# A change to a kernel

A Trainium2 kernel in raw Bass. Each change is traced through the code before it is run; then its result is given, and at the end why.

## The inputs

From the reference program:

~~~python
kernel_name = 'mk_decoder_preln_d1_seqx_r4_7cb0f6'
~~~

The reference program's inputs, by name, type and shape:

~~~text
x: float32 [2, 1024, 256]
ctx_768: float32 [2, 77, 192]
L0_attn_Wq: float32 [256, 256]
L0_attn_bq: float32 [256]
L0_attn_Wk: float32 [256, 256]
L0_attn_bk: float32 [256]
L0_attn_Wv: float32 [256, 256]
L0_attn_bv: float32 [256]
L0_attn_Wo: float32 [256, 256]
L0_attn_bo: float32 [256]
L0_attn_Wrf: float32 [1, 16, 16, 64]
L0_xattn_Wq: float32 [256, 256]
L0_xattn_bq: float32 [256]
L0_xattn_Wk: float32 [192, 256]
L0_xattn_bk: float32 [256]
L0_xattn_Wv: float32 [192, 256]
L0_xattn_bv: float32 [256]
L0_xattn_Wo: float32 [256, 256]
L0_xattn_bo: float32 [256]
L0_ffn_w_q: float32 [256, 512]
L0_ffn_w_k: float32 [256, 512]
L0_ffn_w_gate: float32 [256, 64]
L0_ffn_value_experts: float32 [8, 8, 256, 64]
L0_ffn_output_experts: float32 [8, 8, 64, 256]
~~~

## The kernel

This version passes the check below. Parts that the changes do not touch are left out, as marked.

~~~python
import concourse.bass as bass
from concourse import mybir
from contextlib import ExitStack
def decoder_layer(nc: bass.Bass, d, out: bass.AP):
    fp32 = mybir.dt.float32
    fp32r = mybir.dt.float32r
    bf16 = mybir.dt.bfloat16
    u32 = mybir.dt.uint32
    ALU = mybir.AluOpType
    ACT = mybir.ActivationFunctionType
    AX = mybir.AxisListType
    ACROSS_MAX = bass.bass_isa.ReduceOp.max
    P = 128
    B, S, D = d["x"].shape
    TT = S // P
    CH = 512
    NC = S // CH
    TC = CH // P
    DA = D // P
    HALF = P // 2
    H1, HD1, NF = 16, 16, 64
    V1W = HD1 + 1
    PAIRS1 = H1 // 2
    WIN = 3 * 2 * V1W
    EPS_LN = 1e-5
    H2, HD2 = 8, 32
    DCP, SKV = d["ctxT"].shape[0], d["ctxT"].shape[2] // B
    V2W = HD2 + 1
    K2 = H2 * SKV
    K2C = -(-K2 // P)
    K2L = K2 - (K2C - 1) * P
    FIRST2 = [c * P // SKV for c in range(K2C)]
    HEADS2 = [(min((c + 1) * P, K2) - 1) // SKV + 1 - FIRST2[c] for c in range(K2C)]
    WIDE2 = max(HEADS2) * V2W
    SCALE2 = float(HD2) ** -0.5
    H3, HD3, E3 = 8, 64, 8
    PAIRS3 = H3 // 2
    SCALE3 = float(HD3) ** -0.5
    HK = H3 * HD3
    G = H3 * E3
    BLOCKS = [(c, j) for c in range(NC) for j in range(TC * (c + 1))]
    NB = len(BLOCKS)
    NEP = E3 * PAIRS3
    RING = 4
    LAG = 2
    SLOTS = 2
    AHEAD = 3
    ctx = ExitStack()
    with ctx:
        def sb(name, shape, dt=fp32):
            return ctx.enter_context(nc.sbuf_tensor(name, shape, dt))
        X = sb("X", [P, B, TT, D])
        WkT, WqT, WvT, WoT = (sb(n, [P, DA, D]) for n in ("WkT", "WqT", "WvT", "WoT"))
        W0 = sb("W0", [P, DA, H1 // DA * NF])
        W2q, W2o = sb("W2q", [P, DA, D]), sb("W2o", [P, DA, D])
        Wg = sb("Wg", [P, DA, 96])
        expert = sb("expert", [P, 4 * D])
        expert_hi, expert_lo = (sb(n, [P, SLOTS, 4 * D], fp32r) for n in ("expert_hi", "expert_lo"))
        W3_hi, W3_lo = (sb(n, [P, 2, DA, HK], fp32r) for n in ("W3_hi", "W3_lo"))
        wide_hi, wide_lo = (sb(n, [P, DA, S], fp32r) for n in ("wide_hi", "wide_lo"))
        cols = sb("cols", [P, 8])
        rows = sb("rows", [P, 3, D])
        const = sb("const", [P, 2 * P + 96 + G + E3])
        ident = const[:, 0:P]
        eps_blk = const[:, P:2 * P]
        head_of = const[:, 2 * P:2 * P + 96]
        pick_f = const[:, 2 * P + 96:2 * P + 96 + G]
        iota_e = const[:, 2 * P + 96 + G:]
        ident_b = sb("ident_b", [P, P], bf16)
        neg = sb("neg", [P, 2, P], bf16)
        kblk = sb("kblk", [P, B, DA, 4 * SKV])
        vblk = sb("vblk", [P, B, K2C, WIDE2])
        xT = sb("xT", [P, DA, S])
        xn = sb("xn", [P, 2, D])
        st = sb("st", [P, 2, 6])
        mv = sb("mv", [P, 2, 2])
        ve = sb("ve", [P, 2, 1])
        minus_half = sb("minus_half", [P, 1])
        rstd = sb("rstd", [P, 2, 1])
        top = sb("top", [P, 2, H1])
        rc = sb("rc", [P, 2, H1])
        N1_at = lambda k: min(max(0, k - 1), PAIRS1 - 3) * 2 * V1W
        REGION = 15960
        region = sb("region", [P, REGION])
        at = [0]
        def view(words):
            v = region[:, at[0]:at[0] + words]
            at[0] += words
            assert at[0] <= REGION, at
            return v
        W2k = view(2 * D)[0:DCP].rearrange("p (i n) -> p i n", i=2)
        W2v = view(2 * D)[0:DCP].rearrange("p (i n) -> p i n", i=2)
        ctxT = view(2 * B * SKV)[0:DCP].rearrange("p (i n) -> p i n", i=2)
        v2 = expert[0:SKV, 0:B * H2 * V2W].rearrange("p (b h w) -> p b h w", b=B, h=H2)
        bv2 = view(D)
        neg_f = view(2 * P).rearrange("p (i s) -> p i s", i=2)
        at[0] = 0
        E1 = view(TT * H1 * NF).rearrange("p (t n) -> p t n", t=TT)
        kqT = view(DA * S).rearrange("p (a s) -> p a s", a=DA)
        phi_all = view(2 * H1 * NF)
        phi = phi_all.rearrange("p (i n) -> p i n", i=2)
        kk = phi_all.rearrange("p (a s) -> p a s", a=DA)
        V1_all = view((TT - 1) * H1 * V1W + (PAIRS1 - 1) * 2 * V1W + WIN)
        V1 = V1_all[:, 0:TT * H1 * V1W].rearrange("p (t h w) -> p t h w", t=TT, h=H1)
        mk_all = view(TT * H1)
        mk = mk_all.rearrange("p (t h) -> p t h", t=TT)
        ak_all = view(TT * H1)
        ak = ak_all.rearrange("p (t h) -> p t h", t=TT)
        ak_top = view(H1)
        k_max = view(H1)
        N1w = view(PAIRS1 * WIN).rearrange("p (k w) -> p k w", k=PAIRS1)
        at[0] = 0
        cx = view(2 * D).rearrange("p (i n) -> p i n", i=2)
        cxT = view(2 * DA * P).rearrange("p (i a s) -> p i a s", i=2, a=DA)
        phT = view(2 * H1 * NF).rearrange("p (i n) -> p i n", i=2)
        at[0] = 0
        V3 = view(TT * PAIRS3 * 3 * HD3).rearrange("p (t a k) -> p t a k", t=TT, a=PAIRS3)
        V3_heads = V3.rearrange("p t a (i k) -> p t a i k", i=3)[:, :, :, 0:3:2, :]
        V3_ones = V3[:, :, :, HD3:2 * HD3]
        oT = view(PAIRS3 * S).rearrange("p (a s) -> p a s", a=PAIRS3)
        shared = at[0]
        PT = view(RING * CH).rearrange("p (n s) -> p n s", n=RING)
        after = at[0]
        at[0] = shared
        g3, gw, one = (view(TT * G).rearrange("p (t h e) -> p t h e", t=TT, h=H3) for _ in range(3))
        gidx = view(TT * H3).rearrange("p (t h) -> p t h", t=TT)
        at[0] = after
        raw = view(2 * S).rearrange("p (i s) -> p i s", i=2)
        MO = 4
        mo = raw.rearrange("p i (k s) -> p (i k) s", s=CH)
        mo_hi, mo_lo = (v.rearrange("p a (k s) -> p (a k) s", s=CH) for v in (wide_hi[:, :, :], wide_lo[:, :, :]))
        hot = view(TT * G).rearrange("p (t h e) -> p t h e", t=TT, h=H3)
        gtop = view(TT * H3).rearrange("p (t h) -> p t h", t=TT)
        mx = view(2 * NB).rearrange("p (i n) -> p i n", i=2)
        rden = view(S)
        kst, kx, qq, qx = ([sb(f"{n}{i}", [P, S], fp32r) for i in range(2)]
                           for n in ("kst", "kx", "qq", "qx"))
        picks = lambda e: (kst[0], kst[1], qq[0], qq[1])[e // 2][:, e % 2 * HK:(e % 2 + 1) * HK]
        gT = sb("gT", [P, S], fp32r)
        ps = ctx.enter_context(nc.psum_tensor("ps", [P, 8, CH], fp32))
        PER = dict(
            var_ready=3 * TT, rstd_ready=3 * TT, xn_ready=3 * TT, xnT_ps=3 * TT, xT_ready=3 * TT, bias_added=2 * TT,
            k_ps=2 * NC, k_sb=2 * NC, q_ps=2 * NC, q_sb=2 * NC, v_ps=TT, v_sb=TT, kk_sb=1, kk_ps=1,
            fk_ps=TT, fk_sub=TT, e_ready=TT, ak_top_ready=1, k_max_ready=1, ak_ready=1, w_ready=1, wv_ready=1,
            n_ps=2, n_blk=2 * PAIRS1, za_ps=1, n_ready=3,
            f_ps=2 * TT, f_sub=2 * TT, f_exp=2 * TT, fT_ps=2 * TT, fT_sb=2 * TT,
            num_ps=2 * TT, cx_ready=2 * TT, cxT_ps=2 * TT, cxT_sb=2 * TT, y_ps=2 * TT,
            q2_ps=2 * NC, q2_sb=2 * NC,
            gate_ps=NC, gate_exp=NC, g_ready=NC, gT_ps=1, gT_a=1, gT_v=1,
            val_ps=TT * E3, val_a=TT, val_v=TT * (E3 - 1), v3_ready=TT + 1, picks_ready=E3,
            qk_ps=PAIRS3 * 2 * NC, qk_sb=PAIRS3 * 2 * NC, qq_ready=2 * H3, kst_ready=2 * H3, qx_ready=H3, kx_ready=H3, o_sb=2 * H3 * NC,
            s_ps=H3 * NB, s_max=H3 * NB, tile_max=H3, mxT_ps=H3, m_row=H3,
            st_ps=H3 * NB, pt_ready=H3 * NB, av_used=H3 * NB, oT_ready=PAIRS3 * NC - 1 + TC,
            mask_ps=NC * NEP, mo_ready=NC * NEP, mo_hi_ready=NC * NEP, mo_lo_ready=NC * NEP,
            x_lo=TT, windows_clear=1, piece_hi=2 * E3, piece_lo=2 * E3, mo_used=NC * NEP, out_ready=TC,
        )
        sem = {n: ctx.enter_context(nc.semaphore(n)) for n in PER}
        single = ("const_in", "cols_in", "rows_in", "kv_in", "x_first", "x_second", "x_next", "w_a", "w_b", "w_c", "v2_placed", "stored",
                  "cleared", "w3_hi", "w3_lo", "blocks_clear", "casts", "c2k_ps", "c2v_ps", "c2k_sb", "c2v_sb", "dve_step")
        const_in, cols_in, rows_in, kv_in, x_first, x_second, x_next, w_a, w_b, w_c, v2_placed, stored, \
            cleared, w3_hi, w3_lo, blocks_clear, casts, c2k_ps, c2v_ps, c2k_sb, c2v_sb, dve_step = (
                ctx.enter_context(nc.semaphore(n)) for n in single)
        expert_in = ctx.enter_context(nc.semaphore("expert_in"))
        block = ctx.enter_context(nc.Block())
        def until(eng, name, b, k):
            if b * PER[name] + k > 0:
                eng.wait_ge(sem[name], b * PER[name] + k)
        SETUP = 7
        LOADS_KV, LOADS_A, LOADS_B = 5, 4, 4
        N1_RUNS = [(0, 1, 0), (1, PAIRS1 - 1, 2 * V1W), (PAIRS1 - 1, PAIRS1, 4 * V1W)]
        PIECES = 2 * E3
        V2_RUNS = [(h, max(h * SKV, c * P), min((h + 1) * SKV, (c + 1) * P), c)
                   for c in range(K2C) for h in range(FIRST2[c], FIRST2[c] + HEADS2[c])]
        NEXT_PIECE_AT = {(q - E3 - 1) * PAIRS3 * NC + 2: q for q in range(E3 + SLOTS, PIECES)}
        QUERIES_AT = {3: (0,), 4: (1,), 7: (2, 3)}
        OFFSET = (0, 10)
        VALUES_AT = OFFSET[1] + TT + 2
        LAST = VALUES_AT + TT
        GATES_AT, GATE_BANK = (VALUES_AT + 1, VALUES_AT + 4), (6, 5)
        SCORES = [(t, c) for t in range(TT) for c in range(t // TC + 1)]
        SCORES_AT = {3: (0, 1, 2), 4: (3, 4), 5: (5, 6), 6: (7, 8), 7: (9, 10), 8: (11,)}
        MAX_ROW_AT, MASKS_AT = 9, 9
        PROJECT_AT = (3, 5, 7, 10)
        SUM_BANK = (3, 7)
        MAX_BANKS = 3
        max_bank = lambda h, m: ((4, 5, 7) if h == 0 else (0, 1, 2))[m % MAX_BANKS]
        PROJECT_FIRST, SCORES_FIRST = 4 * TT, 5 * TT + 4
        ENDS = [sum(TC * (k + 1) for k in range(c + 1)) for c in range(NC)]
        def due(s, lag):
            return [(a, s - OFFSET[a] - lag) for a in range(2) if 0 <= s - OFFSET[a] - lag < TT]
        def piece_used(eng, b, q):
            if q < E3:
                until(eng, "val_ps", b, (q + 1) * TT)
            else:
                until(eng, "mo_used", b, (q - E3 + 1) * PAIRS3 * NC)
        @block.sync
        def _(sp):
            xv = d["x"].rearrange("b (t p) e -> b p t e", p=P)
            ov = out.rearrange("b (t p) e -> b p t e", p=P)
            sp.dma_start(X[:, 0, 0:TC, :], xv[0, :, 0:TC, :]).then_inc(x_first, 16)
            sp.dma_start(const[:, :], d["const"]).then_inc(const_in, 16)
            sp.dma_start(X[:, 0, TC:TT, :], xv[0, :, TC:TT, :]).then_inc(x_second, 16)
            sp.dma_start(rows[:, :, :], d["rows"]).then_inc(rows_in, 16)
            for w, n in ((W2k, "W2k"), (W2v, "W2v"), (ctxT, "ctxT"), (bv2, "bv2"), (neg_f, "neg_f")):
                sp.dma_start(w, d[n]).then_inc(kv_in, 16)
            sp.dma_start(cols[:, :], d["cols"]).then_inc(cols_in, 16)
            for w, n in ((WkT, "WkT"), (WqT, "WqT"), (WvT, "WvT"), (W0, "W0")):
                sp.dma_start(w[:, :, :], d[n]).then_inc(w_a, 16)
            for w, n in ((WoT, "WoT"), (W2q, "W2q"), (W2o, "W2o"), (Wg, "Wg")):
                sp.dma_start(w[:, :, :], d[n]).then_inc(w_b, 16)
            sp.dma_start(X[:, 1, :, :], xv[1]).then_inc(x_next, 16)
            sp.wait_ge(blocks_clear, 2)
            sp.wait_ge(c2v_sb, B)
            for bb in range(B):
                for h, r0, r1, c in V2_RUNS:
                    w0 = (h - FIRST2[c]) * V2W
                    sp.dma_start(vblk[r0 - c * P:r1 - c * P, bb, c, w0:w0 + V2W],
                                 v2[r0 - h * SKV:r1 - h * SKV, bb, h, :]).then_inc(v2_placed, 16)
            sp.wait_ge(v2_placed, 16 * B * len(V2_RUNS))
            sp.dma_start(expert[:, :], d["W3q"]).then_inc(w_c, 16)
            sp.wait_ge(w3_lo, 1)
            sp.dma_start(expert[:, :], d["W3k"]).then_inc(w_c, 16)
            sp.wait_ge(w3_lo, 2)
            for b in range(B):
                for q in range(PIECES):
                    g = b * PIECES + q
                    until(sp, "piece_lo", 0, g)
                    sp.dma_start(expert[:, :],
                                 d["value_experts" if q < E3 else "output_experts"][:, q % E3, :]
                                 ).then_inc(expert_in, 16)
                for i in range(TC):
                    until(sp, "out_ready", b, i + 1)
                    sp.dma_start(ov[b, :, 2 * i:2 * i + 2, :], X[:, b, 2 * i:2 * i + 2, :]).then_inc(stored, 16)
            sp.wait_ge(stored, B * TC * 16)
        @block.gpsimd
        def _(pool):
            cleared_so_far = [0]
            def clear(what, value):
                pool.memset(what, value).then_inc(cleared, 1)
                cleared_so_far[0] += 1
                pool.wait_ge(cleared, cleared_so_far[0])
            clear(minus_half[:, :], -0.5)
            def piece_low(b, q):
                g = b * PIECES + q
                until(pool, "piece_hi", b, q + 1)
                pool.tensor_tensor(expert_lo[:, g % SLOTS, :], expert[:, :],
                                   expert_hi[:, g % SLOTS, :].bitcast(fp32), ALU.subtract
                                   ).then_inc(sem["piece_lo"], 1)
                until(pool, "piece_lo", b, q + 1)
            def queries_low(b, h):
                i, own = h % 2, HALF * (h % 2)
                until(pool, "qq_ready", b, 2 * h + 1)
                if h >= 2:
                    until(pool, "st_ps", b, (h - 1) * NB)
                pool.tensor_tensor(qx[i][own:own + HALF, :], raw[own:own + HALF, 0, :],
                                   qq[i][own:own + HALF, :].bitcast(fp32), ALU.subtract
                                   ).then_inc(sem["qx_ready"], 1)
                until(pool, "qx_ready", b, h + 1)
            for b in range(B):
                def rstd_of(b, a, t):
                    until(pool, "var_ready", b, a * TT + t + 1)
                    pool.tensor_tensor(rstd[:, t % 2, :], ve[:, t % 2, :], minus_half[:, :],
                                       ALU.pow).then_inc(sem["rstd_ready"], 1)
                    until(pool, "rstd_ready", b, a * TT + t + 1)
                def add_bias(b, a, t):
                    until(pool, "xn_ready", b, a * TT + t + 1)
                    if b + a + t == 0:
                        pool.wait_ge(rows_in, 16)
                    pool.tensor_tensor(X[:, b, t, :], X[:, b, t, :], rows[:, 1 + a, :],
                                       ALU.add).then_inc(sem["bias_added"], 1)
                    until(pool, "bias_added", b, a * TT + t + 1)
                def norm_step(b, a, s):
                    if s < TT:
                        rstd_of(b, a, s)
                    if s and a < 2:
                        add_bias(b, a, s - 1)
                if b == 0:
                    for t in range(TT):
                        rstd_of(b, 0, t)
                    for t in range(TT):
                        add_bias(b, 0, t)
                    for i in range(2):
                        oth = HALF * (1 - i)
                        clear(qx[i][oth:oth + HALF, :].bitcast(fp32), 0.0)
                        clear(kx[i][oth:oth + HALF, :].bitcast(fp32), 0.0)
                        clear(kx[i][oth:oth + TT, :].bitcast(fp32), 1.0)
                until(pool, "oT_ready", b, 0)
                pool.memset(N1w, 0.0).then_inc(sem["windows_clear"], 1)
                until(pool, "windows_clear", b, 1)
                if b == 0:
                    for i in range(2):
                        pool.wait_ge(w3_hi, i + 1)
                        pool.tensor_tensor(W3_lo[:, i].rearrange("p a n -> p (a n)"), expert[:, :],
                                           W3_hi[:, i].rearrange("p a n -> p (a n)").bitcast(fp32), ALU.subtract
                                           ).then_inc(w3_lo, 1)
                        pool.wait_ge(w3_lo, i + 1)
                until(pool, "ak_top_ready", b, 1)
                pool.partition_all_reduce(k_max, ak_top, P, ACROSS_MAX).then_inc(sem["k_max_ready"], 1)
                for q in range(SLOTS):
                    piece_low(b, q)
                for a in (1, 2):
                    for s in range(TT + 1):
                        norm_step(b, a, s)
                pool.memset(V3_ones, 1.0).then_inc(sem["v3_ready"], 1)
                until(pool, "v3_ready", b, 1)
                for q in range(SLOTS, E3 + 1):
                    piece_low(b, q)
                    if q == PROJECT_FIRST // TT + 1:
                        queries_low(b, 0)
                for t in range(TT):
                    until(pool, "val_v", b, TT * (E3 - 2) + t + 1)
                    pool.tensor_tensor(V3_heads[:, t], V3_heads[:, t],
                                       gtop[:, t, :].rearrange("p (a i) -> p a i", i=2).unsqueeze(3)
                                       .broadcast_to([P, PAIRS3, 2, HD3]), ALU.mult).then_inc(sem["v3_ready"], 1)
                    until(pool, "v3_ready", b, t + 2)
                piece_low(b, E3 + 1)
                for h in range(1, H3):
                    queries_low(b, h)
                for e in range(E3):
                    until(pool, "st_ps", b, (H3 - 1 + e // 2 % 2) * NB)
                    until(pool, "picks_ready", b, e)
                    pool.tensor_copy(picks(e).rearrange("p (h k) -> p h k", h=H3),
                                     pick_f.rearrange("p (h e) -> p h e", h=H3)[:, :, e:e + 1]
                                     .broadcast_to([P, H3, HD3])).then_inc(sem["picks_ready"], 1)
                until(pool, "picks_ready", b, E3)
                for m in range(NC * NEP):
                    if m in NEXT_PIECE_AT:
                        piece_low(b, NEXT_PIECE_AT[m])
                    if b + 1 < B and m % 6 == 4 and m // 6 <= TT:
                        norm_step(b + 1, 0, m // 6)
        @block.scalar
        def _(act):
            def copy(dst, src, name):
                act.activation(dst, src, ACT.Copy).then_inc(sem[name], 1)
            def norm_evac(b, a, t):
                until(act, "xnT_ps", b, a * TT + t + 1)
                if a == 2:
                    act.activation(wide_hi[:, :, t * P:(t + 1) * P],
                                   ps[:, 7, 0:D].rearrange("p (a s) -> p a s", a=DA), ACT.Copy)
                copy(xT[:, :, t * P:(t + 1) * P],
                     ps[:, 7 if a else 3, 0:D].rearrange("p (a s) -> p a s", a=DA), "xT_ready")
            def biased(dst, n, bank, col, ready, name, b):
                c, half = n // 2, n % 2
                until(act, ready, b, n + 1)
                act.activation(dst[:, half, c * CH:(c + 1) * CH], ps[:, bank + n % 2, :], ACT.Identity,
                               bias=cols[:, col + half:col + half + 1]).then_inc(sem[name], 1)
            def piece_high(b, q):
                g = b * PIECES + q
                act.wait_ge(expert_in, 16 * (g + 1))
                if g >= SLOTS:
                    piece_used(act, (g - SLOTS) // PIECES, (g - SLOTS) % PIECES)
                copy(expert_hi[:, g % SLOTS, :], expert[:, :], "piece_hi")
            for t in range(TT):
                norm_evac(0, 0, t)
            act.wait_ge(cols_in, 16)
            act.wait_ge(blocks_clear, 2)
            act.wait_ge(c2k_ps, 1)
            for bb in range(B):
                for a in range(DA):
                    for h in range(4):
                        r = HD2 * h
                        last = act.activation(kblk[r:r + HD2, bb, a, h * SKV:(h + 1) * SKV],
                                              ps[r:r + HD2, a, bb * SKV:(bb + 1) * SKV], ACT.Identity,
                                              bias=cols[r:r + HD2, 6 + a:7 + a])
                last.then_inc(c2k_sb, 1)
            for b in range(B):
                for n in range(2 * NC):
                    biased(kqT, n, 2, 2, "k_ps", "k_sb", b)
                until(act, "k_sb", b, 2 * NC)
                act.activation(kk, kqT, ACT.Square).then_inc(sem["kk_sb"], 1)
                for t in range(TT):
                    for n in QUERIES_AT.get(t, ()):
                        biased(kqT, n, 7 - n % 2, 0, "q_ps", "q_sb", b)
                    until(act, "fk_sub", b, t + 1)
                    act.activation(E1[:, t, :], E1[:, t, :], ACT.Exp).then_inc(sem["e_ready"], 1)
                    if b == 0 and t in (1, 4):
                        i = t // 4
                        act.wait_ge(w_c, 16 * (i + 1))
                        act.activation(W3_hi[:, i].rearrange("p a n -> p (a n)"), expert[:, :], ACT.Copy
                                       ).then_inc(w3_hi, 1)
                def gates(c):
                    until(act, "gate_ps", b, c + 1)
                    act.activation(g3[:, c * TC:(c + 1) * TC].rearrange("p t h e -> p (t h e)"),
                                   ps[:, GATE_BANK[c], 0:TC * G], ACT.Exp, scale=-1.0).then_inc(sem["gate_exp"], 1)
                until(act, "ak_ready", b, 1)
                act.activation(ak_all, ak_all, ACT.Exp).then_inc(sem["w_ready"], 1)
                for s in range(LAST):
                    if s in (2, 3):
                        piece_high(b, s - 2)
                    for a, t in due(s, 0):
                        wide, scale = (H1 * NF, 1.0) if a == 0 else (K2, SCALE2)
                        until(act, "f_sub", b, a * TT + t + 1)
                        act.activation(phi[:, t % 2, 0:wide], phi[:, t % 2, 0:wide], ACT.Exp,
                                       scale=scale).then_inc(sem["f_exp"], 1)
                    for a, t in due(s, 1):
                        until(act, "fT_ps", b, a * TT + t + 1)
                        if a + t == 0:
                            until(act, "n_ps", b, 2)
                        if t >= 2:
                            until(act, "num_ps", b, a * TT + t - 1)
                        i = t % 2
                        if a == 0:
                            copy(phT[:, i, :], ps[:, 0:2, :].rearrange("p a s -> p (a s)"), "fT_sb")
                        else:
                            act.activation(phT[:, i, 0:CH], ps[:, 0, :], ACT.Copy)
                            copy(phT[0:K2L, i, CH:CH + P], ps[0:K2L, 1, 0:P], "fT_sb")
                    for a, t in due(s, 3):
                        until(act, "cxT_ps", b, a * TT + t + 1)
                        if t >= 2:
                            until(act, "y_ps", b, a * TT + t - 1)
                        copy(cxT[:, t % 2, :, :], ps[:, 4, 0:D].rearrange("p (a s) -> p a s", a=DA), "cxT_sb")
                    for a, t in due(s, 6):
                        norm_evac(b, a + 1, t)
                        if a == 0 and t % TC == TC - 1:
                            for n in range(2 * (t // TC), 2 * (t // TC) + 2):
                                biased(kqT, n, 2, 4, "q2_ps", "q2_sb", b)
                    if s in GATES_AT:
                        gates(GATES_AT.index(s))
                    if 0 <= (t := s - VALUES_AT) < TT:
                        until(act, "val_ps", b, t + 1)
                        copy(V3_heads[:, t], ps[:, t % 4, :].rearrange("p (a i k) -> p a i k", i=2, k=HD3), "val_a")
                until(act, "gT_ps", b, 1)
                copy(gT[0:G, :].rearrange("p (i s) -> p i s", i=NC), ps[0:G, 4:4 + NC, :], "gT_a")
                def qk_evac(p, n):
                    i, c = n // NC, n % NC
                    until(act, "qk_ps", b, p * 2 * NC + n + 1)
                    if p and n == 0:
                        until(act, "kst_ready", b, 4 * p)
                        until(act, "qx_ready", b, 2 * p)
                        until(act, "kx_ready", b, 2 * p)
                        until(act, "qq_ready", b, 4 * p)
                    act.activation(raw[:, i, c * CH:(c + 1) * CH], ps[:, 6, :], ACT.Copy,
                                   scale=(SCALE3, 1.0)[i]).then_inc(sem["qk_sb"], 1)
                def split(h, k):
                    i, own, oth = h % 2, HALF * (h % 2), HALF * (1 - h % 2)
                    if k == 0:
                        until(act, "qk_sb", b, (h // 2 + 1) * 2 * NC)
                        if h >= 2:
                            until(act, "st_ps", b, (h - 1) * NB)
                        copy(qq[i][own:own + HALF, :], raw[own:own + HALF, 0, :], "qq_ready")
                    elif k == 1:
                        copy(qq[i][oth:oth + HALF, :], raw[own:own + HALF, 0, :], "qq_ready")
                    else:
                        copy(kx[i][own:own + HALF, :], raw[own:own + HALF, 1, :], "kx_ready")
                def masked_high(m):
                    until(act, "mo_ready", b, m + 1)
                    if m >= MO:
                        until(act, "mo_used", b, m - MO + 1)
                    copy(mo_hi[:, m % MO, :], mo[:, m % MO, :], "mo_hi_ready")
                def evacuate(h, c):
                    own, oth, cs = HALF * (h % 2), HALF * (1 - h % 2), slice(c * CH, (c + 1) * CH)
                    until(act, "av_used", b, h * NB + ENDS[c])
                    if h % 2 == 0 and h:
                        until(act, "oT_ready", b, (h // 2 - 1) * NC + c + 1)
                    copy(oT[own:own + HALF, h // 2, cs], ps[own:own + HALF, SUM_BANK[c], :], "o_sb")
                    copy(rden[own:own + HALF, cs], ps[oth:oth + HALF, SUM_BANK[c], :], "o_sb")
                for q in range(SLOTS, E3 + SLOTS):
                    piece_high(b, q)
                    if q == PROJECT_FIRST // TT + 1:
                        for n in range(2 * NC):
                            qk_evac(0, n)
                        for k in range(3):
                            split(0, k)
                for h in range(H3):
                    for n, (c, j) in enumerate(BLOCKS):
                        lo = max(0, j - TC * c) * P
                        g = h * NB + n
                        until(act, "st_ps", b, g + 1)
                        if g >= RING:
                            until(act, "av_used", b, g - RING + 1)
                        act.activation(PT[:, g % RING, lo:CH], ps[:, 4 + g % 2, 0:CH - lo], ACT.Exp
                                       ).then_inc(sem["pt_ready"], 1)
                        if h + 1 < H3 and n < 3:
                            split(h + 1, n)
                        if h + 1 == H3 and n == MASKS_AT + 1:
                            masked_high(0)
                        if n == LAG and h:
                            evacuate(h - 1, 1)
                        if n == ENDS[0] + LAG:
                            evacuate(h, 0)
                        if n in PROJECT_AT and h % 2 == 0 and h + 2 < H3:
                            qk_evac(h // 2 + 1, PROJECT_AT.index(n))
                evacuate(H3 - 1, 1)
                for m in range(NC * NEP):
                    if m:
                        masked_high(m)
                    if m in NEXT_PIECE_AT:
                        piece_high(b, NEXT_PIECE_AT[m])
                    if b + 1 < B and m % 6 == 5 and 1 <= m // 6 <= TT:
                        norm_evac(b + 1, 0, m // 6 - 1)
        @block.vector
        def _(dve):
            steps = [0]
            def step(ins):
                steps[0] += 1
                ins.then_inc(dve_step, 1)
                dve.wait_ge(dve_step, steps[0])
            def norm_stats(b, a, t):
                i = t % 2
                step(dve.bn_stats(st[:, i, :], X[:, b, t, :]))
                step(dve.bn_aggr(mv[:, i, :], st[:, i, :]))
                dve.tensor_scalar(ve[:, i, :], mv[:, i, 1:2], EPS_LN, None, ALU.add).then_inc(sem["var_ready"], 1)
            def norm_apply(b, a, t):
                i, idx = t % 2, a * TT + t
                x = X[:, b, t, :]
                until(dve, "rstd_ready", b, idx + 1)
                if idx >= 2:
                    until(dve, "xnT_ps", b, idx - 1)
                dve.tensor_scalar(xn[:, i, :], x, mv[:, i, 0:1], rstd[:, i, 0:1],
                                  ALU.subtract, ALU.mult).then_inc(sem["xn_ready"], 1)
            dve.memset(kblk[:, :, :, :], 0.0).then_inc(blocks_clear, 1)
            dve.memset(vblk[:, :, :, :], 0.0).then_inc(blocks_clear, 1)
# ... lines 513 to 531 left out
            for b in range(B):
                step(dve.memset(V1_all, 1.0))
                for t in range(TT):
                    f = ps[:, 2 - 2 * (t % 2):4 - 2 * (t % 2), :].rearrange("p a (h f) -> p (a h) f", f=NF)
                    until(dve, "fk_ps", b, t + 1)
                    step(dve.tensor_reduce(mk[:, t, :], f, AX.X, ALU.max))
                    dve.tensor_tensor(E1[:, t, :].rearrange("p (h f) -> p h f", f=NF), f,
                                      mk[:, t, :].unsqueeze(2).broadcast_to([P, H1, NF]),
                                      ALU.subtract).then_inc(sem["fk_sub"], 1)
                    until(dve, "v_ps", b, t + 1)
                    dve.tensor_tensor(V1[:, t, :, 0:HD1],
                                      ps[:, 4 + t % 2, 0:D].rearrange("p (h k) -> p h k", h=H1),
                                      rows[:, 0, :].rearrange("p (h k) -> p h k", h=H1),
                                      ALU.add).then_inc(sem["v_sb"], 1)
                until(dve, "kk_ps", b, 1)
                step(dve.scalar_tensor_tensor(ak_all, ps[:, 6, 0:TT * H1], -0.5, mk_all, ALU.mult, ALU.add))
                dve.tensor_reduce(ak_top, ak.rearrange("p t h -> p h t"), AX.X, ALU.max
                                  ).then_inc(sem["ak_top_ready"], 1)
# ... lines 550 to 566 left out
                until(dve, "k_max_ready", b, 1)
                dve.tensor_tensor(ak, ak, k_max.unsqueeze(1).broadcast_to([P, TT, H1]),
                                  ALU.subtract).then_inc(sem["ak_ready"], 1)
                until(dve, "w_ready", b, 1)
                dve.tensor_tensor(V1.rearrange("p t h w -> p (t h) w"), V1.rearrange("p t h w -> p (t h) w"),
                                  ak_all.unsqueeze(2).broadcast_to([P, TT * H1, V1W]),
                                  ALU.mult).then_inc(sem["wv_ready"], 1)
                for s in range(LAST):
# ... lines 575 to 582 left out
                    for a, t in due(s, 0):
                        i = t % 2
                        H = (H1, H2)[a]
                        until(dve, "f_ps", b, a * TT + t + 1)
                        if a == 0:
                            f = ps[:, 2:4, :].rearrange("p a (h f) -> p (a h) f", f=NF)
                            o = phi[:, i, :].rearrange("p (h f) -> p h f", f=NF)
                            m, mb = top[:, i, 0:H], top[:, i, 0:H].unsqueeze(2).broadcast_to([P, H, NF])
                        else:
                            f = ps[:, 2:4, 0:4 * SKV].rearrange("p a (h f) -> p a h f", f=SKV)
                            o = phi[:, i, 0:K2].rearrange("p (a h f) -> p a h f", a=DA, f=SKV)
                            m = top[:, i, 0:H].rearrange("p (a h) -> p a h", a=DA)
                            mb = m.unsqueeze(3).broadcast_to([P, DA, 4, SKV])
                        step(dve.tensor_reduce(m, f, AX.X, ALU.max))
                        if t >= 2:
                            until(dve, "fT_ps", b, a * TT + t - 1)
                        dve.tensor_tensor(o, f, mb, ALU.subtract).then_inc(sem["f_sub"], 1)
                    if s == 1:
                        until(dve, "n_ps", b, 2)
# ... lines 602 to 609 left out
                    for a, t in due(s, 2):
                        i = t % 2
                        H, HD, W = (H1, HD1, V1W) if a == 0 else (H2, HD2, V2W)
# ... lines 613 to 617 left out
                        dve.tensor_tensor(cx[:, i, :].rearrange("p (h k) -> p h k", h=H), num[:, :, 0:HD],
                                          rc[:, i, 0:H].unsqueeze(2).broadcast_to([P, H, HD]),
                                          ALU.mult).then_inc(sem["cx_ready"], 1)
                    for a, t in due(s, 5):
                        norm_apply(b, a + 1, t)
                    for a, t in due(s, 7):
                        if a:
                            cs = slice(t * P, (t + 1) * P)
                            until(dve, "xT_ready", b, 2 * TT + t + 1)
                            dve.tensor_tensor(wide_lo[:, :, cs], xT[:, :, cs], wide_hi[:, :, cs].bitcast(fp32),
                                              ALU.subtract).then_inc(sem["x_lo"], 1)
                    for a, t in due(s, 4):
                        until(dve, "y_ps", b, a * TT + t + 1)
                        until(dve, "bias_added", b, a * TT + t + 1)
# ... lines 632 to 637 left out
                def split(h):
                    i, own, oth = h % 2, HALF * (h % 2), HALF * (1 - h % 2)
                    until(dve, "qk_sb", b, (h // 2 + 1) * 2 * NC)
                    if h >= 2:
                        until(dve, "st_ps", b, (h - 1) * NB)
                    dve.tensor_copy(kst[i][own:own + HALF, :], raw[own:own + HALF, 1, :]
                                    ).then_inc(sem["kst_ready"], 1)
                    until(dve, "kst_ready", b, 2 * h + 1)
                    dve.tensor_tensor(kst[i][oth:oth + HALF, :], raw[own:own + HALF, 1, :],
                                      kst[i][own:own + HALF, :].bitcast(fp32), ALU.subtract
                                      ).then_inc(sem["kst_ready"], 1)
                def maximum(h, m):
                    i, (t, c) = h % 2, SCORES[m]
                    if h >= 2 and m == 0:
                        until(dve, "mxT_ps", b, h - 1)
                    w, at_mx = min(CH, (t + 1) * P - c * CH), t + c * (TT - TC)
                    until(dve, "s_ps", b, h * NB + m + 1)
                    dve.tensor_reduce(mx[:, i, at_mx:at_mx + 1], ps[:, max_bank(h, m), 0:w], AX.X, ALU.max
                                      ).then_inc(sem["s_max"], 1)
                    if m == NB - 1:
                        until(dve, "s_max", b, (h + 1) * NB)
                        dve.tensor_tensor(mx[:, i, TC:TT], mx[:, i, TC:TT], mx[:, i, TT:NB], ALU.max
                                          ).then_inc(sem["tile_max"], 1)
                def max_row(h):
                    i, oth = h % 2, HALF * (1 - h % 2)
                    until(dve, "mxT_ps", b, h + 1)
                    if b == 0 and h < 2:
                        dve.wait_ge(cleared, SETUP)
                    dve.scalar_tensor_tensor(qx[i][oth:oth + TT, :].rearrange("p (t s) -> p t s", t=TT),
                                             ps[0:TT, 6, 0:P].unsqueeze(1).broadcast_to([TT, TT, P]), -1.0,
                                             ident[0:TT, 0:TT].unsqueeze(2).broadcast_to([TT, TT, P]),
                                             ALU.mult, ALU.mult).then_inc(sem["m_row"], 1)
                def normalise(p, c, k=0, parts=1):
                    cs = slice(c * CH + k * CH // parts, c * CH + (k + 1) * CH // parts)
                    until(dve, "o_sb", b, 2 * (NC * (2 * p + 1) + c + 1))
                    step(dve.reciprocal(rden[:, cs], rden[:, cs]))
                    dve.tensor_tensor(oT[:, p, cs], oT[:, p, cs], rden[:, cs], ALU.mult
                                      ).then_inc(sem["oT_ready"], 1)
# ... lines 676 to 698 left out
                def masked(m):
                    p, c = m // NC % PAIRS3, m % NC
                    until(dve, "mask_ps", b, m + 1)
                    if m >= MO:
                        until(dve, "mo_lo_ready", b, m - MO + 1)
                    dve.tensor_tensor(mo[:, m % MO, :], ps[:, m % AHEAD, :], oT[:, p, c * CH:(c + 1) * CH],
                                      ALU.mult).then_inc(sem["mo_ready"], 1)
# ... lines 706 to 736 left out
        def _(pe):
            mm = pe.matmul
            def norm_transpose(b, a, t):
                idx = a * TT + t
                until(pe, "xn_ready", b, idx + 1)
                until(pe, "xT_ready", b, idx)
                for h in range(DA):
                    last = pe.transpose(ps[:, 7 if a else 3, h * P:(h + 1) * P], xn[:, t % 2, h * P:(h + 1) * P], ident)
                last.then_inc(sem["xnT_ps"], 1)
            def values(b, n):
# ... lines 747 to 762 left out
                last.then_inc(sem["val_ps"], 1)
            def projection(n, bank, w, name):
                c, half = n // 2, n % 2
                for i in range(DA):
                    last = mm(ps[:, bank + n % 2, :], w[:, i, half * P:(half + 1) * P],
                              xT[:, i, c * CH:(c + 1) * CH], start=(i == 0), stop=(i == DA - 1))
                last.then_inc(sem[name], 1)
            def cross_keys_values():
                pe.wait_ge(kv_in, 16 * LOADS_KV)
                for a in range(DA):
                    for i in range(2):
                        last = mm(ps[:, a, 0:B * SKV], W2k[:, i, a * P:(a + 1) * P], ctxT[:, i, :],
                                  start=(i == 0), stop=(i == 1))
                last.then_inc(c2k_ps, 1)
                for bb in range(B):
                    for i in range(2):
                        last = mm(ps[0:SKV, 6 + bb, 0:D], ctxT[:, i, bb * SKV:(bb + 1) * SKV], W2v[:, i, :],
                                  start=(i == 0), stop=(i == 1))
                    last.then_inc(c2v_ps, 1)
# ... lines 782 to 786 left out
            for b in range(B):
# ... lines 788 to 823 left out
                def gates(c):
                    until(pe, "xT_ready", b, 2 * TT + (c + 1) * TC)
                    until(pe, "cx_ready", b, 2 * TT)
                    if c:
                        until(pe, "var_ready", b, 3 * TT)
                    for t in range(TC):
                        for i in range(DA):
                            last = mm(ps[:, GATE_BANK[c], t * G:t * G + 96],
                                      xT[:, i, (c * TC + t) * P:(c * TC + t + 1) * P], Wg[:, i, :],
                                      start=(t + i == 0), stop=(t == TC - 1 and i == DA - 1), skip_group_check=True)
                    last.then_inc(sem["gate_ps"], 1)
                for s in range(LAST):
                    for a, t in due(s, 0):
                        if a and t == 0:
                            pe.wait_ge(v2_placed, 16 * B * len(V2_RUNS))
                        if a:
                            until(pe, "q2_sb", b, 2 * (t // TC + 1) if s <= TT + 5 else 2 * NC)
                        until(pe, "f_sub", b, a * TT + t)
                        for i in range(DA):
                            if a == 0:
                                last = mm(ps[:, 2 + i, :], kqT[:, i, t * P:(t + 1) * P], W0[:, i, :],
                                          start=True, stop=True)
                            else:
                                last = mm(ps[:, 2 + i, 0:4 * SKV], kqT[:, i, t * P:(t + 1) * P],
                                          kblk[:, b, i, :], start=True, stop=True)
                        last.then_inc(sem["f_ps"], 1)
                    if s == 2:
# ... lines 851 to 854 left out
                        last.then_inc(sem["za_ps"], 1)
                    for a, t in due(s, 1):
                        until(pe, "f_exp", b, a * TT + t + 1)
                        until(pe, "fk_sub", b, TT)
                        until(pe, "fT_sb", b, a * TT + t)
                        for k in range((PAIRS1, K2C)[a]):
                            r = P if a == 0 else min(P, K2 - k * P)
                            last = pe.transpose(ps[0:r, k // TC, k % TC * P:(k % TC + 1) * P],
                                                phi[:, t % 2, k * P:k * P + r], ident)
                        last.then_inc(sem["fT_ps"], 1)
                    if s < 2:
# ... lines 866 to 872 left out
                        last.then_inc(sem["n_ps"], 1)
                    for a, t in due(s, 2):
                        until(pe, "fT_sb", b, a * TT + t + 1)
                        until(pe, "cx_ready", b, a * TT + t)
# ... lines 877 to 879 left out
                        for k in range(chunks):
                            if a == 0:
                                w0, w, r, src = N1_at(k), WIN, P, N1w[:, k, :]
                            else:
                                w0, w, r = FIRST2[k] * V2W, HEADS2[k] * V2W, min(P, K2 - k * P)
                                src = vblk[0:r, b, k, 0:w]
                            last = mm(ps[:, 6, w0:w0 + w], phT[0:r, t % 2, k * P:(k + 1) * P], src,
                                      start=(k == 0), stop=(k == chunks - 1), skip_group_check=True)
                        last.then_inc(sem["num_ps"], 1)
                    for a, t in due(s, 3):
                        until(pe, "cx_ready", b, a * TT + t + 1)
                        until(pe, "cxT_sb", b, a * TT + t)
                        for h in range(DA):
                            last = pe.transpose(ps[:, 4, h * P:(h + 1) * P], cx[:, t % 2, h * P:(h + 1) * P], ident)
                        last.then_inc(sem["cxT_ps"], 1)
                    for a, t in due(s, 4):
                        until(pe, "cxT_sb", b, a * TT + t + 1)
                        if a + t:
# ... lines 898 to 901 left out
                        last.then_inc(sem["y_ps"], 1)
                    for a, t in due(s, 6):
                        norm_transpose(b, a + 1, t)
                        if a == 0 and t % TC == TC - 1:
                            until(pe, "xT_ready", b, TT + t + 1)
                            until(pe, "f_sub", b, TT + max(0, s - OFFSET[1] + 1))
                            for n in range(2 * (t // TC), 2 * (t // TC) + 2):
                                if n >= 2:
                                    until(pe, "q2_sb", b, n - 1)
                                projection(n, 2, W2q, "q2_ps")
                    if s in GATES_AT:
                        gates(GATES_AT.index(s))
                    if 0 <= (t := s - VALUES_AT) < TT:
                        until(pe, "xT_ready", b, 2 * TT + t + 1)
                        if t == 0:
                            until(pe, "f_sub", b, 2 * TT)
                            until(pe, "fT_sb", b, 2 * TT)
                        values(b, t)
                def project(p, n):
                    which, c = n // NC, n % NC
                    until(pe, "qk_sb", b, p * 2 * NC + n)
                    if n in (0, 2 * NC - 1) and p:
                        until(pe, "m_row", b, 2 * p - 1 + (n > 0))
                    parts = [(w, x, i) for i in range(DA)
                             for w, x in ((W3_hi, wide_hi), (W3_lo, wide_hi), (W3_hi, wide_lo))]
                    for k, (w, x, i) in enumerate(parts):
                        last = mm(ps[:, 6, :], w[:, which, i, p * P:(p + 1) * P], x[:, i, c * CH:(c + 1) * CH],
                                  start=(k == 0), stop=(k == len(parts) - 1))
                    last.then_inc(sem["qk_ps"], 1)
# ... lines 931 to 946 left out
                def max_rows(h):
                    until(pe, "tile_max", b, h + 1)
                    until(pe, "qk_sb", b, min((h + 1) // 2 + 1, PAIRS3) * 2 * NC - (h % 2 and h + 1 < H3))
                    pe.transpose(ps[0:TT, 6, 0:P], mx[:, h % 2, 0:TT], ident).then_inc(sem["mxT_ps"], 1)
# ... lines 951 to 981 left out
                def mask(m):
                    n, c = m // NC, m % NC
                    e, p = n // PAIRS3, n % PAIRS3
                    until(pe, "mo_ready", b, m - AHEAD + 1)
                    until(pe, "picks_ready", b, e + 1)
                    mm(ps[:, m % AHEAD, :], picks(e)[:, p * P:(p + 1) * P], gT[:, c * CH:(c + 1) * CH],
                       start=True, stop=True).then_inc(sem["mask_ps"], 1)
# ... lines 989 to 1041 left out
def kernel(x, ctx_768, L0_attn_Wq, L0_attn_bq, L0_attn_Wk, L0_attn_bk, L0_attn_Wv, L0_attn_bv, L0_attn_Wo,
# ... lines 1043 to 1048 left out
    P = 128
    arr = lambda a: np.asarray(a)
    def halves(w):
        w = arr(w)
        return w.reshape(w.shape[0] // P, P, -1).transpose(1, 0, 2)
    x, c = arr(x), arr(ctx_768)
    B, S, D = x.shape
    DC = c.shape[2]
    f = x.dtype
    wrf = arr(L0_attn_Wrf)[0]
    H1, HD1, NF = wrf.shape
    w0 = np.zeros((2, 8, HD1, 8, NF), f)
    for h in range(H1):
        w0[h // 8, h % 8, :, h % 8, :] = wrf[h]
    ve, oe = arr(L0_ffn_value_experts), arr(L0_ffn_output_experts)
    E, H, _, K = ve.shape
# ... lines 1065 to 1069 left out
    TT = S // P
    const = np.concatenate([
        np.eye(P), np.where(r // NF == k // NF, 1e-6, 0.0),
        (r // HD1 == np.arange(96)[None, :]), (r % (H * E) == np.arange(H * E)[None, :]),
        np.tile(np.arange(E)[None, :], (P, 1))], axis=1).astype(f)
    data = {
# ... lines 1076 to 1078 left out
        "WvT": halves(arr(L0_attn_Wv).T), "WoT": halves(arr(L0_attn_Wo).T),
        "W0": w0.reshape(2, P, 8 * NF).transpose(1, 0, 2),
        "W2q": halves(L0_xattn_Wq), "W2o": halves(L0_xattn_Wo),
        "W2k": arr(L0_xattn_Wk).reshape(2, DC // 2, D).transpose(1, 0, 2),
# ... lines 1083 to 1094 left out
    for name, a in data.items():
        a = np.ascontiguousarray(a)
        arrays[f"in_{name}"] = a
        d[name] = nc.dram_tensor(f"in_{name}", a.shape, mybir.dt.from_np(a.dtype), kind="ExternalInput").ap()
    out = nc.dram_tensor("out_0", (B, S, D), mybir.dt.from_np(x.dtype), kind="ExternalOutput").ap()
# ... lines 1100 to 1103 left out
~~~

## The check

Each version is built for the chip and then run in the instruction-level simulator with its race detector on. The run must end, and the outputs must be finite and agree with the reference within bounds. A version can fail by a data race, a semaphore race, a deadlock, NaN or inf, wrong values, a read of memory that it has not written, or a refusal by the build. The simulator fills memory that was never written with NaN and refuses most reads of bytes that still belong to an earlier tile.

## Change 1, to the kernel above

~~~diff
--- before.py
+++ after.py
@@ -174,7 +174,7 @@
         NEXT_PIECE_AT = {(q - E3 - 1) * PAIRS3 * NC + 2: q for q in range(E3 + SLOTS, PIECES)}
         QUERIES_AT = {3: (0,), 4: (1,), 7: (2, 3)}
         OFFSET = (0, 10)
-        VALUES_AT = OFFSET[1] + TT + 2
+        VALUES_AT = OFFSET[1] + TT + 1
         LAST = VALUES_AT + TT
         GATES_AT, GATE_BANK = (VALUES_AT + 1, VALUES_AT + 4), (6, 5)
         SCORES = [(t, c) for t in range(TT) for c in range(t // TC + 1)]
@@ -387,11 +387,6 @@
                 for s in range(LAST):
                     if s in (2, 3):
                         piece_high(b, s - 2)
-                    for a, t in due(s, 0):
-                        wide, scale = (H1 * NF, 1.0) if a == 0 else (K2, SCALE2)
-                        until(act, "f_sub", b, a * TT + t + 1)
-                        act.activation(phi[:, t % 2, 0:wide], phi[:, t % 2, 0:wide], ACT.Exp,
-                                       scale=scale).then_inc(sem["f_exp"], 1)
                     for a, t in due(s, 1):
                         until(act, "fT_ps", b, a * TT + t + 1)
                         if a + t == 0:
@@ -404,6 +399,11 @@
                         else:
                             act.activation(phT[:, i, 0:CH], ps[:, 0, :], ACT.Copy)
                             copy(phT[0:K2L, i, CH:CH + P], ps[0:K2L, 1, 0:P], "fT_sb")
+                    for a, t in due(s, 0):
+                        wide, scale = (H1 * NF, 1.0) if a == 0 else (K2, SCALE2)
+                        until(act, "f_sub", b, a * TT + t + 1)
+                        act.activation(phi[:, t % 2, 0:wide], phi[:, t % 2, 0:wide], ACT.Exp,
+                                       scale=scale).then_inc(sem["f_exp"], 1)
                     for a, t in due(s, 3):
                         until(act, "cxT_ps", b, a * TT + t + 1)
                         if t >= 2:
~~~

### Trace

1. The diff, hunk by hunk.
- Hunk 1: `VALUES_AT` loses one. This moves `LAST`, `GATES_AT`, the values matmuls into `ps` banks `t % 4`, and the ACT copies into `V3_heads[:, t]` (`val_ps`, `val_a`).
- Hunk 2: removes the ACT `due(s, 0)` block: `f_sub` wait, Exp in place on `phi`, `f_exp` increment.
- Hunk 3: puts the same block back, with its wait, after `due(s, 1)` (`fT_ps`, `n_ps`, `num_ps`, copies into `phT`, `fT_sb`).

2. Sizes. `SCORES` has 12 entries, so TT=8, NC=2, TC=4; D=256, DA=2. VALUES_AT goes from 20 to 19, LAST from 28 to 27, GATES_AT from (21, 24) to (20, 23). For a=1, `due(s, lag)` gives t = s-10-lag.

3. Does the Exp move close a cycle?
- s=0: ACT has no due-1 item; it waits `f_sub` 1 and posts `f_exp` 1.
- s=1: ACT first waits `fT_ps` 1. PE issues that after f matmul 1 (needs `f_sub` 1) and `f_exp` 1, both available. ACT also waits `n_ps` 2, issued by PE at s=1. The wait lines inside that block are left out. The printed waits before it need nothing from Exp 1. DVE's f_sub(1) needs only f_ps(1).
- s=5: ACT waits `fT_ps` 5 and `num_ps` 3; PE issues num(2) at s=4. Then it waits `f_sub` 6, which needs f_ps(5) and fT_ps(3).
- s=18: only fT(7) of a=1 remains, with Exp 7 done at s=17.
No cycle shows in printed code. Exp still writes `phi[:, t % 2]` behind `f_sub`, which stands behind `fT_ps` of t-2, so the slot is free.

4. Gates one step earlier. gates(0) at s=20 needs xT_ready 2*TT+4 (norm_evac t=3 at s=19) and cx_ready 2*TT (t=7 at s=19). gates(1) at s=23 needs xT_ready for t=7; PE issues that transpose under due 6 of s=23, before gates(1), and ACT evacuates it before its own gates(1). `g3` begins at word 6144+4096=10240, overlaying `phi` (10240 to 12288); the last phi transpose is at s=18, ahead of gate_ps on the in-order PE. This closes.

5. Values banks. values(0) at s=19 waits f_sub 2*TT and fT_sb 2*TT, so banks 2, 3 and 0, 1 have been read. xT_ready 2*TT+1 comes from ACT s=16. No deadlock: those ACT items precede s=19. The body of `values` is partly left out.

6. ACT's destination. The region is reused from word 0: `cx` is 0..512 (slots 0..256, 256..512), `cxT` 512..1024 (slots 512..768, 768..1024), `phT` 1024..3072. `V3` also starts at 0, 768 words per t. `V3_heads[:, 0]` writes, in each 192 words, 0..64 and 128..192: that is 0..64, 128..256, 320..448, 512..640, 704..768. It touches cx slots 0 and 1, and cxT slot 0.

7. With VALUES_AT=20, did something order this? PE at s=20 transposes cx of t=7 (due 3), does y of t=6 (due 4, reads cxT slot 0), then values(0). TensorE matmuls complete in program order, as the Trainium skill's tensor-engine page states, so `val_ps` 1 implied both reads were over. V3_heads[:, 1] (768..1536) likewise stood behind y of t=7 at s=21.

8. With VALUES_AT=19. PE at s=19: num of t=7, cx transpose of t=6, y of t=5, values(0), val_ps +1. At s=20: cx transpose of t=7, y of t=6.
ACT at s=19: due 3 copies t=6 into `cxT[:, 0]`, posts cxT_sb 15, then waits only `val_ps` 1 and copies into `V3_heads[:, 0]`, over cxT 512..640 and 704..768. PE's y(6) waits cxT_sb 15 and reads 512..768. Is there another wait between the two? y(6) comes after values(0) on PE, so val_ps 1 does not cover it. Left-out lines 898 to 901 are on PE, in the block of y; those of y(6) come after values(0) and could not hold back the ACT copy, whose waits are all printed. ACT can overwrite before or during the read.

9. Second overlap. DVE at s=19 writes `cx[:, 1]` (256..512) for t=7 after num_ps; ACT writes 320..448 after val_ps 1. Neither engine waits for the other. PE then reads it at s=20 for cxT. Also unordered.

10. Other V3 slots. V3_heads[:, 1] at s=20 covers cxT slot 1 (768..1024), copied by ACT at s=20 for t=7 and read by y(7) at s=21: the same fault. phT (num t=7 at s=19) is read before values(0), so slots 2 and 3 are safe.

11. Weighing. The Exp reorder appears sound and a deadlock is not shown. The unordered ACT write over cxT and cx against PE and DVE is present on every schedule, and the race detector should meet it before wrong values are compared. Forecast: a data race in SBUF.

Verdict before the run: it fails with a data race (chance of passing: 3 in 100).

### Result

The version failed with a data race.

~~~text
RaceCondition: Single-core race (core 0)
WRITE(region) without proper synchronization with prior op READ(region) which is PE instruction #492, but this WRITE is only synchronized with PE instructions through #491.
Prior Instruction I-6014 :  PE Matmult wait:S[cxT_sb]>=15 out=[dt.float32@ps_set+2048:[[4096, 128], [1, 128]]] in=[dt.float32@const_set:[[424, 128], [1, 128]], dt.float32@region_set+256:[[15960, 128], [1, 128]]] start_tensor_calc=True stop_tensor_calc=True is_transpose=True tile_size=(128, 128) tile_position=(0, 0) 
Current Instruction I-955 : ACT Activation wait:S[val_ps]>=1 out=[dt.float32@region_set:[[15960, 128], [192, 4], [128, 2], [1, 64]]] in=[dt.float32@ps_set:[[4096, 128], [1, 512]], 0, 1, 0] func=ActivationFunctionType.Copy  update:S[val_a]++1
~~~

## Trying a fix

Step 9 found it: PE #492, waiting `cxT_sb` 15, transposes `cx[:, 1]` at region+256, while ACT's `V3_heads[:, 0]` copy waits only `val_ps` 1. The copy needs `y_ps` 15, which also cures step 8; step 10's slot needs 16. ACT is where both unordered writes issue.

~~~diff
--- before.py
+++ after.py
@@ -419,4 +419,6 @@
                     if 0 <= (t := s - VALUES_AT) < TT:
                         until(act, "val_ps", b, t + 1)
+                        if t < 2:
+                            until(act, "y_ps", b, 2 * TT - 1 + t)
                         copy(V3_heads[:, t], ps[:, t % 4, :].rearrange("p (a i k) -> p a i k", i=2, k=HD3), "val_a")
                 until(act, "gT_ps", b, 1)
~~~

On PE, `y_ps` 15 follows the t=7 transposes, which wait for DVE's write, and the read of `cxT[:, 0]`; 16 covers `cxT[:, 1]`. The new risk is a cycle: ACT now waits at s=19 for PE's s=20, but it has posted `cxT_sb` 15 first, and `cxT_sb` 16 comes before the second wait. Left-out PE and DVE waits, or a second fault in the earlier gates, could still surface; a pass is likely. Chance of passing: 87 in 100.

The patched version passed the check.

The run bears out the missing order and shows that no deadlock follows in the simulator; the patched version was not run on a chip. The patch cures the fault: `y_ps` 15 and 16 are the counts that the `cxT` reads need, and 15 also covers the t=7 transposes. It gives up the overlap of ACT's first two value copies with y(6) and y(7); the earlier matmuls, gates and Exp move stay.

## Why change 1 failed

The deciding rule comes from the code and the message: a PE increment does not cover PE work issued after it. Before the change, program order on PE put the last reads ahead of the increment that ACT awaited. A chip could give wrong values too (not run): the Trainium skill's architecture page says engines run in parallel, ordered only by semaphores, and nothing here orders the overwrite.

The trace in hindsight. The forecast was right. Steps 6 to 9 decided it; step 9 holds the reported pair. Step 8 led with y(6) reading `cxT` slot 0, a real second overlap but later on PE than the reported read.

Step 8 is false in "then waits only `val_ps` 1": `norm_evac(b, 2, 3)` stands between at s=19 and waits `xnT_ps` 20. PE posts that at s=19 too, before `values(b, 0)`, so the race stands.

The overlaps of steps 8 to 10 remain in the patched version, now ordered by `y_ps`. That version keeps the Exp move and the earlier gates, and its pass supports steps 3 and 4 in the simulator. Steps 3 and 5 leaned partly on left-out lines.

To carry over. When a stage is moved earlier, list the overlaid views its output covers and check that each last read or write of them is still ordered before the overwrite, through the waits and program order that lead to it. A wait on an engine's increment gives that order only for the work which that increment covers.
